# A change to a kernel

A Trainium2 kernel in raw Bass. Each change is traced through the code before it is run; then its result is given, and at the end why.

## The inputs

From the reference program:

~~~python
kernel_name = 'mk_decoder_postln_d2_seqx_r4_7ba172'
~~~

The reference program's inputs, by name, type and shape:

~~~text
x: float32 [8, 256, 256]
ctx_1024: float32 [8, 256, 256]
mask_BxS2_if1: int32 [8, 256]
L0_attn_wq: float32 [256, 256]
L0_attn_wk: float32 [256, 256]
L0_attn_wv: float32 [256, 256]
L0_attn_wg: float32 [256, 256]
L0_attn_wo: float32 [256, 256]
L0_attn_ln_w: float32 [256]
L0_attn_ln_b: float32 [256]
L0_xattn_Wq: float32 [256, 256]
L0_xattn_Wk: float32 [256, 256]
L0_xattn_Wv: float32 [256, 256]
L0_xattn_Wo: float32 [256, 256]
L0_ffn_norm_w: float32 [256]
L0_ffn_router_w: float32 [256, 8]
L0_ffn_w1: float32 [8, 256, 512]
L0_ffn_w3: float32 [8, 256, 512]
L0_ffn_w2: float32 [8, 512, 256]
L1_attn_WQ: float32 [256, 256]
L1_attn_WK: float32 [256, 256]
L1_attn_WV: float32 [256, 256]
L1_attn_WO: float32 [256, 256]
L1_xattn_Wq: float32 [256, 256]
L1_xattn_bq: float32 [256]
L1_xattn_Wk: float32 [256, 256]
L1_xattn_bk: float32 [256]
L1_xattn_Wv: float32 [256, 256]
L1_xattn_bv: float32 [256]
L1_xattn_Wp: float32 [256, 256]
L1_xattn_bp: float32 [256]
L1_ffn_gate_w: float32 [8, 256]
L1_ffn_gate_b: float32 [8]
L1_ffn_w1: float32 [8, 256, 256]
L1_ffn_b1: float32 [8, 256]
L1_ffn_w3: float32 [8, 256, 256]
L1_ffn_b3: float32 [8, 256]
L1_ffn_w2: float32 [8, 256, 256]
L1_ffn_b2: float32 [8, 256]
L1_ffn_ws1: float32 [512, 256]
L1_ffn_bs1: float32 [512]
L1_ffn_ws3: float32 [512, 256]
L1_ffn_bs3: float32 [512]
L1_ffn_ws2: float32 [256, 512]
L1_ffn_bs2: float32 [256]
~~~

## The kernel

This version passes the check below. Parts that the changes do not touch are left out, as marked.

~~~python
from contextlib import ExitStack
import numpy as np
import concourse.bass as bass
from concourse import mybir
F32 = mybir.dt.float32
BF16 = mybir.dt.bfloat16
F16 = mybir.dt.float16
I32 = mybir.dt.int32
ALU = mybir.AluOpType
ACT = mybir.ActivationFunctionType
AX = mybir.AxisListType
P = 128
NB = 8
S = 256
D = 256
H = 16
HD = D // H
KC = D // P
TPB = S // P
NT = NB * TPB
# ... lines 21 to 24 left out
PAD = 32
# ... lines 26 to 34 left out
class Ring:
    def __init__(self, psum, first, full, drained):
        self.psum, self.first, self.full_s, self.drained_s = psum, first, full, drained
        self.n = len(full)
        self.base = [0] * self.n
        self.tasks, self.per = {}, [0] * self.n
# ... lines 41 to 61 left out
    def wait_full(self, eng, name, i=0):
        eng.wait_ge(self.full_s[self.tasks[name][0]], self.count(name, i) + 1)
# ... lines 64 to 74 left out
class Steps:
    def __init__(self, eng, sem, base=0, per=0, i=0):
        self.eng, self.sem, self.base, self.per, self.i, self.n = eng, sem, base, per, i, 0
    def __call__(self, ins):
        self.n += 1
        ins.then_inc(self.sem, 1)
        self.eng.wait_ge(self.sem, self.base + self.n + self.per * self.i)
# ... lines 82 to 89 left out
class Banks:
    def __init__(self, psum, full, drained):
        self.psum, self.full_s, self.drained_s = psum, full, drained
        self.n = len(full)
        self.next, self.count, self.last = 0, [0] * self.n, [None] * self.n
        self.parts = {}
# ... lines 96 to 109 left out
    def at(self, name, half=0):
# ... lines 111 to 121 left out
    def filled(self, ins, name, half=0):
        ins.then_inc(self.full_s[self.at(name, half)[0]], 1)
    def wait_full(self, eng, name, half=0):
        k, count, _ = self.at(name, half)
        eng.wait_ge(self.full_s[k], count)
    def drained(self, ins, name, half=0):
        ins.then_inc(self.drained_s[self.at(name, half)[0]], 1)
# ... lines 129 to 132 left out
class Chain:
    def __init__(self, eng, sem, base):
        self.eng, self.sem, self.n = eng, sem, base
    def __call__(self, ins):
        self.n += 1
        ins.then_inc(self.sem, 1)
    def wait(self):
        self.eng.wait_ge(self.sem, self.n)
STRIPS = 4
ROWS = P // STRIPS
PASSES = 3
# ... lines 144 to 152 left out
    R, name = g.banks, ("U", b, n)
# ... lines 154 to 164 left out
def max_scores(pe, g, b, n):
    R, name = g.banks, ("U", b, n)
    q, k = g.queries(b), g.keys(b)
    for c, e in [(n, 0), (n, 1)] if n < KC else [(0, 0), (0, 1), (1, 0), (1, 1)]:
        for r in range(STRIPS):
            if n < KC:
                last = pe.matmul(R.strip(name, r)[:, S * e:S * (e + 1)], q[rows_of(r), c, e, P:S], k[rows_of(r), c, :], start=False, stop=True, skip_group_check=True)
            else:
                at = P * (2 * c + e)
                last = pe.matmul(R.strip(name, r)[:, at:at + P], q[rows_of(r), c, e, 0:P], k[rows_of(r), c, 0:P], start=False, stop=True, skip_group_check=True)
            if e == 1 and c == min(n, KC - 1) and r % 2:
                R.filled(last, name, r // 2)
def weight_scores(pe, g, b, n):
    R, name = g.banks, ("W", b, n)
# ... lines 179 to 182 left out
    for r in range(STRIPS):
# ... lines 184 to 186 left out
        else:
            pe.matmul(R.strip(name, r).rearrange("p (e q) -> p e q", e=4), g.TWO[rows_of(r), :], g.MT[rows_of(r), :, P:S],
                      start=True, stop=False, skip_group_check=True)
    for c in [n] if n < KC else range(KC):
        for r in range(STRIPS):
            if n < KC:
                last = pe.matmul(R.strip(name, r).rearrange("p (e q) -> p e q", e=2), k[rows_of(r), c, 0:P], q[rows_of(r), c, :, :], start=False, stop=True, skip_group_check=True)
            else:
                last = pe.matmul(R.strip(name, r)[:, S * c:S * (c + 1)].rearrange("p (e q) -> p e q", e=2), k[rows_of(r), c, P:S], q[rows_of(r), c, :, P:S],
# ... lines 196 to 198 left out
def later_weights(pool, g, b, n, half):
    g.banks.wait_drained(pool, ("W", b, n), half)
# ... lines 201 to 209 left out
def shifts(pe, g, b):
    R, name = g.banks, ("M", b)
# ... lines 212 to 214 left out
    for q in range(STRIPS):
        for t in range(TPB):
            last = pe.transpose(bank[:, S * q + P * t:S * q + P * (t + 1)], g.MP[:, t, STRIPS * q:STRIPS * (q + 1), :].rearrange("p r k -> p (r k)"), g.IDENTB[:])
    R.filled(last, name)
def value_products(pe, g, name, v, pt):
    R, c = g.banks, name[2]
    R.wait_free(pe, name)
    bank = R.bank(name)
    for e in range(2):
        for r in range(STRIPS):
            pe.matmul(bank[rows_of(r), S * e:S * (e + 1)], v[:, 0, slot_of(c, e, r), :], pt[:, c, r, S * e:S * (e + 1)], start=True, stop=False)
        for r in range(STRIPS):
            at = P * (2 * c + e)
            last = pe.matmul(bank[rows_of(r), S * e + P:S * (e + 1)], v[:, 1, slot_of(c, e, r), :], pt[:, KC, r, at:at + P], start=False, stop=True)
    R.filled(last, name)
def softmax_values(pe, g, b, c):
    R = g.banks
    for n in (c, KC):
        pe.wait_ge(g.weights_masked[n], 2 * (g.attended + b + 1))
    value_products(pe, g, ("sO", b, c), g.values(b), g.PTS)
def tokens_outputs(pe, g, name, source, o):
    R, (_, b, t) = g.banks, name
# ... lines 237 to 239 left out
    for q in range(STRIPS):
        last = pe.transpose(R.bank(name)[:, P * q:P * (q + 1)], o[:, q, P * t:P * (t + 1)], g.IDENT[:])
    R.filled(last, name)
def first_features(pe, g, name, w, xT):
    R = g.banks
    R.wait_free(pe, name)
    for o in range(KC):
        for c in range(KC):
            last = pe.matmul(R.bank(name)[:, S * o:S * (o + 1)], w[:, c, P * o:P * (o + 1)], xT[:, c, :], start=(c == 0), stop=(c == KC - 1))
    R.filled(last, name)
def first_tokens(pe, g, name, w, xT):
    R = g.banks
# ... lines 252 to 256 left out
def transposed(pe, g, name, src, ident):
    R = g.banks
    R.wait_free(pe, name)
    bank = R.bank(name) if ident is g.IDENT else R.bank(name).bitcast(BF16)
    for c in range(KC):
        for t in range(TPB):
            last = pe.transpose(bank[:, S * c + P * t:S * c + P * (t + 1)], src[:, t, P * c:P * (c + 1)], ident[:])
    R.filled(last, name)
def copy_bank(act, g, name, dst, narrow=False):
    R = g.banks
    R.wait_full(act, name)
    src = R.bank(name).bitcast(BF16)[:, 0:KC * S] if narrow else R.bank(name)
    R.drained(act.activation(dst, src.rearrange("p (c t) -> p c t", c=KC), ACT.Copy), name)
def copy_values(act, g, name, dst):
    R = g.banks
    R.wait_full(act, name)
    R.drained(act.activation(dst[:, :, :, 0:HD], R.bank(name).rearrange("p (t h d) -> p t h d", t=TPB, h=H), ACT.Copy), name)
def copy_queries(act, g, name, dst):
    R = g.banks
# ... lines 276 to 280 left out
    R = g.banks
    R.wait_full(act, ("M", b))
    R.drained(act.activation(g.MT[:].rearrange("p q t -> p (q t)"), R.bank(("M", b)).bitcast(BF16), ACT.Copy), ("M", b))
def exponents(act, g, b, n, half):
    R, name = g.banks, ("W", b, n)
# ... lines 286 to 293 left out
    R, name = g.banks, ("U", b, n)
# ... lines 295 to 301 left out
    R.drained(dve.tensor_reduce(dst, src, AX.X, ALU.max, negate=True), name, half)
def split_maxima(dve, chain, g, b):
    for n in range(PASSES):
# ... lines 305 to 311 left out
def divide_tokens(dve, chain, g, b):
    R = g.banks
    for t in range(TPB):
        R.wait_full(dve, ("OY", b, t))
        bank = R.bank(("OY", b, t)).rearrange("p (s k) -> p s k", s=H)
        chain(dve.reciprocal(g.RC[:, t, :].unsqueeze(2), bank[:, :, HD:HD + 1]))
    chain.wait()
    for t in range(TPB):
        bank = R.bank(("OY", b, t)).rearrange("p (s k) -> p s k", s=H)
        R.drained(dve.tensor_tensor(g.YS[:, t, :].rearrange("p (s d) -> p s d", s=H), bank[:, :, 0:HD],
                                    g.RC[:, t, :].unsqueeze(2).broadcast_to([P, H, HD]), ALU.mult), ("OY", b, t))
# ... lines 323 to 351 left out
def tenants_0():
# ... lines 353 to 357 left out
    for turn in range(NB + 5):
# ... lines 359 to 367 left out
        if b4 is not None:
            names += [("W", b4, 1)]
        if b3 is not None:
            names += [("xQ", b3)]
        if b4 is not None:
            names += [("W", b4, 0)]
# ... lines 374 to 389 left out
        if b4 is not None:
            names += [("sO", b4, 1)]
# ... lines 392 to 397 left out
        if b0 is not None:
            names += [("G", b0), ("K", b0)]
        if b2 is not None:
            names += [("rP", b2)]
        if b1 is not None:
            names += [("rO", b1, 0)]
        if b3 is not None:
            names += [("M", b3)]
        if b4 is not None:
            names += [("sO", b4, 0)]
        if b1 is not None:
            names += [("rO", b1, 1)]
        if b3 is not None:
            names += [("W", b3, 2)]
# ... lines 412 to 417 stand in the diff
    WREF, KREF, VREF, GREF, OREF = range(5)
    R.plan(tenants_0(), 0)
    g.hidden = lambda b: g.CP[:, b, :]
    g.queries = lambda b: g.QS[b % 2]
    g.keys = lambda b: g.KS[:, b, :, :]
    g.values = lambda b: g.VS[:, b, :, :, :]
    g.padded = True
    with nc.Block() as block:
        @block.sync
        def _(sp):
            for b in range(NB):
                sp.dma_start(X[:, TPB * b:TPB * (b + 1), :], dram["x"][b].rearrange("(t p) d -> p t d", p=P)).then_inc(g.x_loaded[b], 16)
            for b in range(NB):
# ... lines 431 to 436 stand in the diff
            pool.memset(g.HALF[:], -0.5).then_inc(g.pool_step, 1)
            pool.memset(g.VS[:], 0.0).then_inc(g.cleared, 1)
            pool.wait_ge(g.cleared, 1)
            pool.memset(g.VS[:, :, :, :, HD:HD + 1], 1.0).then_inc(g.cleared, 1)
            pool.dma_start(g.MASKI[:], dram["mask"].partition_broadcast(P)).then_inc(g.mask_loaded, 16)
            pool.wait_ge(g.xvar_ready, 1)
            pool.tensor_tensor(g.XRSTD[:], g.XVE[:], g.HALF[:, 0:NB], ALU.pow).then_inc(g.xrstd_ready, 1)
            pool.wait_ge(g.loaded["lnwb"], 16)
            def gates(b):
                R.wait_drained(pool, ("G", b))
                for t in range(TPB):
                    pool.tensor_tensor(g.BG[b % 2][:, t, :], g.SG[b % 2][:, t, :], g.LNWB[:, 1, :], ALU.mult)
                for t in range(TPB):
                    last = pool.tensor_tensor(g.SG[b % 2][:, t, :], g.SG[b % 2][:, t, :], g.LNWB[:, 0, :], ALU.mult)
                last.then_inc(g.gates_made, 1)
            def causal(b, n, half):
                R.wait_drained(pool, ("T", b, n), half)
                r = 2 * half
                if n < KC:
                    pt = g.PTR[:, n, r:r + 2, :].rearrange("p r (e q) -> p (r e) q", e=2)[:, :, 0:P]
                    pool.affine_select(out=pt, in_=pt, compare_op=ALU.is_ge, fill=0.0, base=0, pattern=[[0, 4], [1, P]], channel_multiplier=-1).then_inc(g.masked[n], 1)
                else:
                    for k in range(2):
                        pt = g.PTR[:, n, r + k, :].rearrange("p (e q) -> p e q", e=4)
# ... lines 461 to 494 left out
        def _(act):
            for name, t in (("wq5", g.WF), ("ident", g.IDENT), ("identb", g.IDENTB), ("deck", g.DECK), ("decq", g.DECQ), ("pair", g.PAIR), ("hiddenb", g.HIDB),
                            ("two", g.TWO), ("lnwb", g.LNWB)):
                act.dma_start(t[:], dram[name].partition_broadcast(P) if name == "lnwb" else dram[name]).then_inc(g.loaded[name], 16)
                if name == "wq5":
                    for n in "kv":
                        act.dma_start(g.W[n][:], dram["a0" + n]).then_inc(g.context_w_loaded, 16)
            for n in "qo":
                act.dma_start(g.W[n][:], dram["a0" + n]).then_inc(g.attn_w_loaded, 16)
            def context(b):
                copy_bank(act, g, ("xK", b), g.KS[:, b, :, :])
                copy_values(act, g, ("xV", b), g.VS[:, b, :, :, :])
# ... lines 507 to 511 left out
            def inputs(b):
                if b:
                    R.wait_full(act, ("V", b - 1))
                copy_bank(act, g, ("xq", b), g.XQT[:], narrow=True)
            def values(b):
                R.wait_full(act, ("V", b))
                for t in range(TPB):
                    last = act.activation(g.VR[:, t, :, 0:HD], R.bank(("V", b))[:, D * t:D * (t + 1)].rearrange("p (h d) -> p h d", h=H), ACT.Copy,
# ... lines 520 to 526 left out
            def decayed(b, n, half):
                R.wait_full(act, ("T", b, n), half)
                R.drained(act.activation(g.PTR[:, n, 2 * half:2 * half + 2, :], R.pair(("T", b, n), half), ACT.Copy), ("T", b, n), half)
            def retained(b, t):
# ... lines 531 to 534 left out
                R.drained(act.activation(g.Y[:, t, :].rearrange("p (h d) -> p h d", h=H), R.bank(name).rearrange("p (h d) -> p h d", h=H)[:, :, 0:HD], ACT.Copy,
                                         scale=g.CVG[b % 4][:, t, 0:1]), name)
            for turn in range(NB + 5):
# ... lines 538 to 550 left out
                if b4 is not None:
                    copy_bank(act, g, ("sO", b4, 1), g.OTS[:, 2:4, :])
# ... lines 553 to 556 left out
                if b1 is not None:
                    copy_bank(act, g, ("rO", b1, 0), g.OTR[:, 0:2, :])
                    copy_bank(act, g, ("rO", b1, 1), g.OTR[:, 2:4, :])
                if b4 is not None:
                    copy_bank(act, g, ("sO", b4, 0), g.OTS[:, 0:2, :])
# ... lines 562 to 583 left out
        def _(dve):
# ... lines 585 to 590 left out
            chain(dve.memset(g.VR[:], 0.0))
# ... lines 592 to 635 left out
            def quantised_input(b):
                level(dve, chain, g.XN[:], g.INV[:], g.XS[:])
                cvg = g.CVG[b % 4]
                chain(dve.tensor_scalar(g.XQ[:], g.XN[:], MAGIC, None, ALU.subtract))
# ... lines 640 to 642 left out
            def decayed_keys(b):
# ... lines 644 to 647 left out
                R.drained(dve.tensor_tensor(g.KR[:], R.bank(("K", b)).rearrange("p (c t) -> p c t", c=KC), g.DECK[:], ALU.mult), ("K", b))
            def decayed_queries(b):
# ... lines 650 to 653 left out
                wide = R.bank(("Q", b)).rearrange("p (c t) -> p c t", c=KC).unsqueeze(2).broadcast_to([P, KC, 2, S])
                R.drained(dve.tensor_tensor(g.QR[:], wide, g.DECQ[:], ALU.mult), ("Q", b))
# ... lines 656 to 713 left out
            def key_masks():
# ... lines 715 to 723 left out
                dve.tensor_tensor(g.CP[:, :, 2 * P:SC], pad[:, :, P:S], own, ALU.add).then_inc(g.pad_ready, 1)
# ... lines 725 to 769 left out
        def _(pe):
            pe.sem_inc(g.pv_done, WEIGHTS)
            g.ring.free_all(pe)
            def context(b):
                pe.wait_ge(g.context_loaded[b % CTX], 16 * (b // CTX + 1))
                first_features(pe, g, ("xK", b), g.W["k"], g.CT[b % CTX])
                first_tokens(pe, g, ("xV", b), g.W["v"], g.CT[b % CTX])
            def project_features(name, w):
                R.wait_drained(pe, ("xq", name[1]))
                R.wait_free(pe, name)
                for o in range(KC):
                    for c in range(KC):
                        at = D * w + P * o
                        last = pe.matmul(R.bank(name)[:, S * o:S * (o + 1)], WQB[:, c, at:at + P], g.XQT[:, c, :], start=(c == 0), stop=(c == KC - 1))
# ... lines 784 to 791 left out
            def retention_scores(b, n):
# ... lines 793 to 797 left out
                for c in [n] if n < KC else range(KC):
                    for r in range(STRIPS):
                        rows = rows_of(r)
                        if n < KC:
                            last = pe.matmul(R.strip(name, r), g.KR[rows, c, 0:P], g.QR[rows, c, :, :].rearrange("p e q -> p (e q)"), start=True, stop=True)
                        else:
                            last = pe.matmul(R.strip(name, r)[:, S * c:S * (c + 1)].rearrange("p (e q) -> p e q", e=2), g.KR[rows, c, P:S], g.QR[rows, c, :, P:S], start=True, stop=True)
                        if c == min(n, KC - 1) and r % 2:
                            R.filled(last, name, r // 2)
            def retention_values(b, c):
# ... lines 808 to 810 left out
                value_products(pe, g, ("rO", b, c), g.VR, g.PTR)
            def input_transposes(b):
                pe.wait_ge(g.xq_ready, b + 1)
                transposed(pe, g, ("xq", b), g.XQ, g.IDENTB)
# ... lines 815 to 824 left out
            def softmax_queries(b):
                R.wait_drained(pe, ("XT", b))
                first_features(pe, g, ("xQ", b), g.W["q"], g.XT)
# ... lines 828 to 838 left out
            def outputs(b):
                R.wait_drained(pe, ("OT", b))
                first_tokens(pe, g, ("xO", b), g.W["o"], g.OTT)
# ... lines 842 to 854 left out
            for turn in range(NB + 5):
                b0, b1, b2, b3, b4, b5 = stages(turn, 6)
                if b5 is not None:
                    tokens_outputs(pe, g, ("OY", b5, 0), "sO", g.OTS)
                    tokens_outputs(pe, g, ("OY", b5, 1), "sO", g.OTS)
                if b2 is not None:
                    tokens_outputs(pe, g, ("rY", b2, 0), "rO", g.OTR)
                    tokens_outputs(pe, g, ("rY", b2, 1), "rO", g.OTR)
# ... lines 863 to 876 left out
                if b1 is not None:
                    project_tokens(("V", b1), ("xq", b1), VREF, g.XQT)
# ... lines 879 to 903 left out
                if b0 is not None:
                    project_tokens(("G", b0), ("xq", b0), GREF, g.XQT)
# ... lines 906 to 922 left out
def settle(eng, g):
    eng.sem_inc(g.settled, 1)
E = 8
TILES = 2 * NT + E - 1
XSLOTS = 4
PEELED = 3
SCATTER_LAG = 6
BT = 4
BLOCKS = NT // BT
QUARTERS = 4
QT = NT // QUARTERS
def moe_layer(nc, g, dram, out, layer):
    with ExitStack() as scope:
        def ab(name, shape, dt=F32):
# ... lines 937 to 948 stand in the diff
        else:
            g.BCOL = ab("BCOL", [P, E, 2 * FH // P])
        for turn in range(2 - layer):
            with ExitStack() as buffers:
                route_buffers(nc, g, buffers, layer, turn)
                route_tokens(nc, g, dram, layer, turn)
            with ExitStack() as buffers:
                tile_buffers(nc, g, buffers, layer)
# ... lines 957 to 963 stand in the diff
        return scope.enter_context(nc.sbuf_tensor(f"{name}_{g.moe}", shape, dt))
    g.ZNT = ab("ZNT", [P, KC, NT * P]) if layer else g.NORMED_T
    if turn:
        room = ab("ROOM", [P, 4 * QT * D])
        g.SQUARES = room[:].rearrange("p (t d) -> p t d", t=NT)
        g.places = quarter_places(room[:]) + quarter_places(g.NORMED.rearrange("p t d -> p (t d)"))
    g.TMAX, g.LOGIT, g.SCORE = ab("TMAX", [P, NT]), ab("LOGIT", [P, NT, E]), ab("SCORE", [P, NT, E])
    g.RANK, g.LEFT, g.TOP = ab("RANK", [P, NT, E]), ab("LEFT", [P, NT, E]), ab("TOP", [P, NT])
    g.CHOSEN, g.BOTH = ab("CHOSEN", [P, 2, NT, E]), ab("BOTH", [P, NT, E], BF16)
    g.PAIRS, g.SUMS = ab("PAIRS", [P, 2, NT, E]), ab("SUMS", [P, 2, NT])
    g.TOTAL, g.TILE, g.UPTO, g.CUM, g.BASE = ab("TOTAL", [P, E]), ab("TILE", [P, E]), ab("UPTO", [P, E, E]), ab("CUM", [P, E]), ab("BASE", [P, E])
    g.PLACE, g.PF, g.PJ = ab("PLACE", [P, NT, E]), ab("PF", [P, 2, NT]), ab("PJ", [P, 2, NT])
    g.PJH, g.PSH = ab("PJH", [P, 2, NT], F16), ab("PSH", [P, 2, NT], F16)
    g.ROW1, g.ROWS1, g.NONE = ab("ROW1", [P, TILES]), ab("ROWS1", [P, TILES]), ab("NONE", [P, TILES])
    g.OJ = ab("OJ", [P, 2, TILES, NT], F16)
    g.OS = room[:, 0:P * NT].bitcast(F16).rearrange("p (n s t) -> p n s t", n=2, t=NT) if turn else ab("OS", [P, 2, P, NT], F16)
    g.LE, g.ENDED = ab("LE", [P, TILES, E]), ab("ENDED", [P, TILES])
# ... lines 981 to 985 left out
    else:
        g.W1, g.W3, g.W2 = ab("W1", [P, KC * 4 * P]), ab("W3", [P, KC * 4 * P]), ab("W2", [P, 4 * D])
        g.HT = [ab(f"HT{u}", [P, 4, 4 * P]) for u in range(2)]
        g.SL, g.BIAS, g.CW = ab("SL", [P, RING, 4 * P]), ab("BIAS", [P, 2, 4]), ab("CW", [P, NT, E + 1])
        g.B2, g.CWT = ab("B2", [E + 1, D]), ab("CWT", [E + 1, NT * P])
def quarter_places(room):
    room = room.rearrange("p (k n t d) -> p k n t d", k=2, n=2, t=QT)
    return [room[:, k, :, :, :] for k in range(2)]
def tile_buffers(nc, g, scope, layer):
    def ab(name, shape, dt=F32):
        return scope.enter_context(nc.sbuf_tensor(f"{name}_{g.moe}", shape, dt))
# ... lines 997 to 999 left out
    g.BT, g.WCUR = ab("BT", [P, 2, 2 * g.FC]), place[:, 0:2 * KC * 2 * g.FH].rearrange("p (k c n) -> p k c n", k=2, c=KC)
    if layer == 1:
        g.places = quarter_places(place[:]) + quarter_places(ab("PLACE_H", [P, 4 * QT * D])[:])
ROUTE_CONST = E * E + E + P + 2 * TILES + NT
def route_constants():
    rows = [np.tril(np.ones((E, E))).reshape(-1), E - np.arange(E), np.arange(P), np.arange(TILES), NT * P + 1 + np.arange(TILES) % 2]
    same = np.tile(np.concatenate(rows), (P, 1))
    token = np.arange(NT)[None, :] * P + np.arange(P)[:, None] + 1
    return np.concatenate([same, token], axis=1).astype(np.float32)
PLACE_STEPS = 8, 3
def route_tokens(nc, g, dram, layer, turn):
    R, X = g.ring, g.X
    k = g.moe + 1
    first_load = layer == 1 or turn == 0
    FC = 4
# ... lines 1015 to 1034 left out
    const = iter(np.cumsum([0, E * E, E, P, TILES, TILES, NT]))
    at = next(const)
    parts = []
    for end in const:
        parts.append(g.CONST[:, at:end])
        at = end
    upto, order, row_number, tile_number, spare_row, token = parts
    upto = upto.rearrange("p (a b) -> p a b", a=E)
    each, pairs = [P, NT, E], [P, 2, NT, E]
# ... lines 1044 to 1085 left out
    def gates(dve, step):
        step(dve.reciprocal(g.TMAX[:], g.TMAX[:]))
        for n in range(2):
            step(dve.tensor_tensor(g.GATE[n][:], g.SUMS[:, n, :], g.TMAX[:], ALU.mult))
        if layer == 0:
            step(dve.tensor_tensor(g.TOP[:], g.GATE[0][:], g.GATE[1][:], ALU.add))
            step(dve.tensor_scalar(g.TOP[:], g.TOP[:], 1e-9, None, ALU.add))
            step(dve.reciprocal(g.TOP[:], g.TOP[:]))
            for n in range(2):
                step(dve.tensor_tensor(g.GATE[n][:], g.GATE[n][:], g.TOP[:], ALU.mult))
    def place_pairs(dve, step):
        R.wait_full(dve, ("count",))
        bank = R.bank(("count",))
        step(dve.tensor_reduce(g.TOTAL[:], bank[:, NT * E:2 * NT * E].rearrange("p (t e) -> p e t", e=E), AX.X, ALU.add))
# ... lines 1100 to 1104 left out
        step(dve.tensor_tensor(g.UPTO[:], upto, g.TILE[:].unsqueeze(1).broadcast_to([P, E, E]), ALU.mult))
# ... lines 1106 to 1110 left out
        R.drained(dve.scalar_tensor_tensor(g.PLACE[:], g.BASE[:].unsqueeze(1).broadcast_to(each), float(P), bank[:, 0:NT * E].rearrange("p (t e) -> p t e", e=E), ALU.mult, ALU.add), ("count",))
# ... lines 1112 to 1135 left out
        wide = [P, TILES, E]
# ... lines 1137 to 1140 left out
        step(dve.tensor_scalar(g.EXP[:], g.ENDED[:], float(E - 1), None, ALU.min))
        yield
    def make_lists(dve, step):
        first, second = (R.bank(("index", n))[:, 0:TILES] for n in range(2))
        for n in range(2):
            R.wait_full(dve, ("index", n))
        step(dve.tensor_copy(g.ROW1[:], first))
        step(dve.tensor_tensor(g.ROWS1[:], g.ROW1[:], second, ALU.add))
        dve.tensor_scalar(g.IDX[:], g.ROWS1[:], 1.0, 0.0, ALU.subtract, ALU.max).then_inc(g.idx_ready, 1)
        R.drained(dve.tensor_scalar(g.ROW1[:], first, 0.0, float(NT * P), ALU.is_equal, ALU.mult), ("index", 0))
# ... lines 1151 to 1184 left out
    def count(pe):
# ... lines 1186 to 1189 left out
        pe.matmul(bank[:, NT * E:2 * NT * E], g.TRIB[:, 1, :], both, start=True, stop=True)
        pe.matmul(bank[:, 0:NT * E], g.TRIB[:, 0, :], both, start=True, stop=True)
        for by in range(1, NT):
            last = pe.matmul(bank[:, E * by:NT * E], g.TRIB[:, 1, :], both[:, 0:E * (NT - by)], start=False, stop=True, skip_group_check=True)
        R.filled(last, ("count",))
    def shared_tensor(pe):
        def output(n):
            R.wait_all_drained(pe, [("h3", n, f) for f in range(FC)])
            for p in range(BT // 2):
                R.wait_free(pe, ("o", n, p))
                for t in range(2):
# ... lines 1201 to 1203 left out
                    at = (BT * n + 2 * p + t) * P
                    last = pe.matmul(R.bank(("o", n, p))[:, D * t:D * (t + 1)], g.CWT[:, at:at + P], g.B2[:], start=False, stop=True)
# ... lines 1206 to 1208 left out
        for n in range(BLOCKS):
            for f in range(FC):
                for which, wt in (("h1", g.W1), ("h3", g.W3)):
                    R.wait_free(pe, (which, n, f))
                    for c in range(KC):
                        at = (c * FC + f) * P
                        last = pe.matmul(R.bank((which, n, f)), wt[:, at:at + P], g.ZNT[:, c, BT * P * n:BT * P * (n + 1)], start=(c == 0), stop=(c == KC - 1))
                    R.filled(last, (which, n, f))
            if n == 0:
                count(pe)
                pe.wait_ge(g.gates_ready, 1)
                for b in range(BLOCKS):
                    R.wait_free(pe, ("gT", b))
                    for t in range(BT):
                        last = pe.transpose(R.bank(("gT", b))[0:E + 1, P * t:P * (t + 1)], g.CW[:, BT * b + t, 0:E + 1], g.IDENT[:])
# ... lines 1224 to 1231 left out
    with nc.Block(no_gpsimd_drain=True) as block:
        @block.sync
        def _(sp):
            if first_load:
                sp.dma_start(g.RW[:], dram[f"router_{layer}"]).then_inc(g.router_loaded, 16)
                if layer == 1:
                    sp.dma_start(g.ROW[:], dram["gate_b"].partition_broadcast(P)).then_inc(g.router_loaded, 16)
                sp.dma_start(g.CONST[:], dram["route"]).then_inc(g.router_loaded, 16)
                sp.dma_start(g.TRIB[:], dram["earlier"]).then_inc(g.router_loaded, 16)
                if layer == 0:
                    sp.dma_start(g.NORMW[:], dram["normw"]).then_inc(g.router_loaded, 16)
            if layer == 1:
                sp.dma_start(g.BIAS[:], dram["bshared"]).then_inc(g.bias_loaded, 16)
                sp.dma_start(g.B2[:], dram["b2"]).then_inc(g.bias_loaded, 16)
                for t, name in ((g.W1, "ws1"), (g.W3, "ws3"), (g.W2, "ws2")):
# ... lines 1247 to 1253 stand in the diff
                    store_rows(sp, X, b)
            if first_load:
                for e in range(E):
                    load(e)
            if turn:
                token_loads(sp, g, 0)
            sp.wait_ge(g.rows_stored, k * BLOCKS * 16)
        @block.gpsimd
        def _(pool):
            if layer == 0:
                for b in range(BLOCKS):
                    tiles = slice(BT * b, BT * (b + 1))
                    pool.wait_ge(g.squares_ready, (k - 1) * BLOCKS + b + 1)
                    pool.tensor_tensor(g.TRSTD[:, tiles], g.SQ[:, tiles], g.TPOW[:, tiles], ALU.pow).then_inc(g.rms_ready, 1)
# ... lines 1268 to 1277 left out
        def _(act):
# ... lines 1279 to 1300 left out
            if layer == 1:
                act.wait_ge(g.bias_loaded, 48)
                for n in range(BLOCKS):
                    for f in range(FC):
                        at = n * FC + f
                        R.wait_full(act, ("h1", n, f))
                        R.drained(act.activation(g.SL[:, at % RING, :], R.bank(("h1", n, f)), ACT.Silu, bias=g.BIAS[:, 0, f:f + 1]), ("h1", n, f))
                    if n == 0:
                        for b in range(BLOCKS):
                            R.wait_full(act, ("gT", b))
                            R.drained(act.activation(g.CWT[:, BT * P * b:BT * P * (b + 1)], R.bank(("gT", b))[0:E + 1, :], ACT.Copy), ("gT", b))
        @block.vector
        def _(dve):
# ... lines 1314 to 1320 left out
            def router_weights():
                dve.wait_ge(g.router_loaded, (4 if layer == 0 else 8) * 16)
                if layer == 0:
                    dve.tensor_tensor(g.RWN[:, :, 0:E], g.RW[:], g.NORMW[:].unsqueeze(2).broadcast_to([P, KC, E]), ALU.mult).then_inc(g.rwn_ready, 1)
                else:
                    dve.tensor_copy(g.RWN[:, :, 0:E], g.RW[:]).then_inc(g.rwn_ready, 1)
# ... lines 1327 to 1344 left out
            by_block = [P, BLOCKS, BT, E]
            scores = R.bank(("lt",)).rearrange("p (t b e) -> p b t e", t=BT, b=BLOCKS)[:, :, :, 0:E]
# ... lines 1347 to 1357 left out
            if layer == 1:
# ... lines 1359 to 1363 left out
                dve.tensor_tensor(g.CW[:, :, 0:E], g.SCORE[:], g.BOTH[:], ALU.mult).then_inc(g.gates_ready, 1)
# ... lines 1365 to 1397 left out
def token_loads(sp, g, r):
    sp.wait_ge(g.y_free, XSLOTS + (r + 1) * TILES)
    for k, (first, end) in enumerate(PIECES):
        q, t = divmod(first, QT)
        for n in range(2):
            at = (NT * n + first) * P
            sp.dma_start(g.places[q][:, n, t:t + end - first, :], g.y_dram[at:at + (end - first) * P, :].rearrange("(t p) d -> p t d", p=P)).then_inc(g.g_loaded[k], 16)
def token_sums(dve, g, step, r, q):
    X = g.X
    for k, (first, end) in enumerate(PIECES):
        if first // QT == q:
            dve.wait_ge(g.g_loaded[k], (r + 1) * 32)
            for t in range(first, end):
                last = dve.scalar_tensor_tensor(X[:, t, :], g.places[q][:, 0, t - QT * q, :], g.GATE[0][:, t:t + 1], X[:, t, :], ALU.mult, ALU.add)
            step(last)
            for t in range(first, end):
                last = dve.scalar_tensor_tensor(X[:, t, :], g.places[q][:, 1, t - QT * q, :], g.GATE[1][:, t:t + 1], X[:, t, :], ALU.mult, ALU.add)
# ... lines 1415 to 1430 left out
def quarter_normalised(dve, g, layer, q):
    X = g.X
# ... lines 1433 to 1437 left out
def expert_tiles(nc, g, dram, out, layer, turn):
    X, FH, FC = g.X, g.FH, g.FC
# ... lines 1440 to 1443 left out
    assert LOOPED % XSLOTS == 0 and XSLOTS % 2 == 0 and PEELED >= 2
# ... lines 1445 to 1460 left out
    with nc.Block(no_gpsimd_drain=True) as block:
# ... lines 1462 to 1495 left out
        def _(sp):
            if layer == 0 and turn == 1:
                sp.wait_ge(g.t_full, base + 2 * XSLOTS)
                for n in "kvqo":
                    sp.dma_start(g.W[n][:], dram["a1" + n]).then_inc(g.one_loaded, 16)
                for name, t in (("rowmask", g.RM), ("block", g.BLK)):
                    sp.dma_start(t[:], dram[name]).then_inc(g.one_loaded, 16)
                sp.dma_start(g.LB[:], dram["linb"].partition_broadcast(P)).then_inc(g.one_loaded, 16)
                for n in "qkvp":
                    sp.dma_start(g.LW[n][:], dram["l" + n]).then_inc(g.one_loaded, 16)
            if layer == 1:
                token_loads(sp, g, r)
                for j in range(NT // 2):
                    sp.wait_ge(g.final_ready, NT // 2 + j + 1)
                    sp.dma_start(out.rearrange("b (t p) d -> p (b t) d", p=P)[:, 2 * j:2 * j + 2, :], X[:, 2 * j:2 * j + 2, :]).then_inc(g.stored, 16)
                sp.wait_ge(g.stored, 16 * (NT // 2))
        @block.scalar
        def _(act):
# ... lines 1514 to 1523 left out
            def silu(i, c):
# ... lines 1525 to 1527 left out
                if layer == 0:
                    act.activation(g.SLT[:, c % 2, :, :].rearrange("p f t -> p (f t)"), H1[c % 2][:, 0:FH], ACT.Silu).then_inc(g.silu_ready, 1)
# ... lines 1530 to 1550 left out
        def _(dve):
            def weights(i, c):
# ... lines 1553 to 1560 left out
                dve.tensor_copy(g.WCUR[:, c % 2, :, :].rearrange("p c n -> p (c n)"), g.WA[:, bass.ds(e, 1), :, :].rearrange("p a c n -> p (a c n)")).then_inc(g.w_ready, 1)
            def hidden(i, c):
# ... lines 1563 to 1566 left out
                if layer == 0:
                    dve.tensor_tensor(g.HH[:, c % 2, :, :].rearrange("p f t -> p (f t)"), H3[c % 2][:, 0:FH], g.SLT[:, c % 2, :, :].rearrange("p f t -> p (f t)"), ALU.mult).then_inc(g.hh_ready, 1)
# ... lines 1569 to 1577 left out
            dve.wait_ge(g.w_loaded, (layer + 1) * 2 * E * 16)
# ... lines 1579 to 1588 left out
        def _(pe):
            def expert(i, c):
                return pe.value_load(g.EXP[0:1, bass.ds(tile(i, c), 1)], min_val=0, max_val=E - 1)
            def weights(w, e, c, n0, n1):
# ... lines 1593 to 1628 left out
            pe.wait_ge(g.w_loaded, (layer + 1) * 2 * E * 16)
# ... lines 1630 to 1679 left out
def attention_block_1(nc, g, dram):
    R, X = g.banks, g.X
# ... lines 1682 to 1691 left out
    with nc.Block() as block:
        @block.sync
        def _(sp):
            token_loads(sp, g, 1)
            for b in range(NB):
                if b >= SLOTS:
                    R.wait_full(sp, ("lV", b - SLOTS))
                    R.wait_full(sp, ("lK", b - SLOTS))
                sp.dma_start(g.CT[b % SLOTS][:], dram["ctxT"][b]).then_inc(g.ctx_loaded[b % SLOTS], 16)
# ... lines 1701 to 1900 left out
        def _(pe):
            pe.wait_ge(g.one_loaded, 11 * 16)
            def projected(first, name, w):
                R.wait_drained(pe, ("XT", name[1]))
                first(pe, g, name, w, g.XT)
# ... lines 1906 to 1909 left out
            def outputs(b):
                R.wait_drained(pe, ("OT", b))
                first_tokens(pe, g, ("xO", b), g.W["o"], g.OTT)
# ... lines 1913 to 1922 left out
            def linear_context(name, w):
                pe.wait_ge(g.ctx_loaded[name[1] % SLOTS], 16 * (name[1] // SLOTS + 1))
                first_tokens(pe, g, name, w, g.CT[name[1] % SLOTS])
# ... lines 1926 to 1951 left out
            for turn in range(NB + 5):
                b0, b1, b2, b3, b4, b5 = stages(turn, 6)
                if b1 is not None:
                    projected(first_features, ("K", b1), g.W["k"])
# ... lines 1956 to 1958 left out
                if b1 is not None:
                    projected(first_tokens, ("V", b1), g.W["v"])
                if b3 is not None:
                    tokens_outputs(pe, g, ("OY", b3, 1), "sO", g.OTS)
                    tokens_outputs(pe, g, ("OY", b3, 0), "sO", g.OTS)
# ... lines 1964 to 1985 left out
                if b0 is not None:
                    projected(first_features, ("Q", b0), g.W["q"])
# ... lines 1988 to 2010 left out
def build(nc, dram, out):
    with ExitStack() as ctx:
        g = Buffers()
        def sb(name, shape, dt=F32):
            return ctx.enter_context(nc.sbuf_tensor(name, shape, dt))
        def sem(name):
            return ctx.enter_context(nc.semaphore(name))
        def slots(name, shape, dt=F32):
            return [sb(f"{name}{s}", shape, dt) for s in range(SLOTS)]
        psum = ctx.enter_context(nc.psum_tensor("psum", [P, 8, 512], F32))
# ... lines 2021 to 2026 left out
        g.context_loaded, g.context_w_loaded = [sem(f"context_loaded{k}") for k in range(CTX)], sem("context_w_loaded")
# ... lines 2028 to 2030 left out
        g.one_loaded = sem("one_loaded")
# ... lines 2032 to 2048 left out
        g.masked, g.weights_masked = [sem(f"masked{n}") for n in range(PASSES)], [sem(f"weights_masked{n}") for n in range(PASSES)]
# ... lines 2050 to 2068 left out
        g.w_loaded = sem("w_loaded")
        g.shared_loaded = sem("shared_loaded")
        g.rows_stored = sem("rows_stored")
        g.chosen_ready = sem("chosen_ready")
        g.onehot_ready = sem("onehot_ready")
        g.t_full, g.t_drained = sem("t_full"), sem("t_drained")
        g.h1_full, g.h3_full, g.o_full = sem("h1_full"), sem("h3_full"), sem("o_full")
        g.silu_ready, g.hb_ready, g.hh_ready, g.w_ready = sem("silu_ready"), sem("hb_ready"), sem("hh_ready"), sem("w_ready")
        g.y_ready, g.y_free, g.g_used = sem("y_ready"), sem("y_free"), sem("g_used")
        g.xs_loaded = [sem(f"xs_loaded{n}") for n in range(XSLOTS)]
        g.y_stored = [sem(f"y_stored{n}") for n in range(XSLOTS)]
        g.g_loaded, g.idx_ready = [sem(f"g_loaded{n}") for n in range(len(PIECES))], sem("idx_ready")
        g.pv_base, g.o_base, g.rstd_base, g.exp_base = WEIGHTS, 1, 0, 0
        g.moe = g.scopes = 0
# ... lines 2083 to 2101 stand in the diff
    def part(size):
        nonlocal at
        at += size
        return shared[:, at - size:at]
    g.W = {n: part(KC * D).rearrange("p (c d) -> p c d", c=KC) for n in "qkvo"}
    g.LW = {n: part(KC * D).rearrange("p (c d) -> p c d", c=KC) for n in "qkvp"}
    g.LB, g.BLK, g.RM = part(4 * D).rearrange("p (n d) -> p n d", n=4), part(P), part(2 * HPC).rearrange("p (n h) -> p n h", n=2)
def linear_buffers(nc, g, scope):
# ... lines 2110 to 2115 stand in the diff
    g.CT = [ab(f"CT{k}", [P, KC, S]) for k in range(SLOTS)]
    g.stats = {kind: statistics(g, ab, kind) for kind in ("one", "two")}
    g.LT, g.QXT, g.LOT = (ab(n, [P, KC, S]) for n in ("LT", "QXT", "LOT"))
    g.KE, g.QE, g.QN, g.YL, g.YP = (ab(n, [P, TPB, D]) for n in ("KE", "QE", "QN", "YL", "YP"))
    g.XP = [ab(f"XP{p}", [P, TPB, D]) for p in range(2)]
    g.GK, g.GQ = ab("GK", [P, TPB * H]), ab("GQ", [P, TPB * H])
    g.VA, g.KVS = [ab(f"VA{p}", [P, TPB, KC, P + 1]) for p in range(2)], ab("KVS", [P, KC, P + HPC])
    g.DI = ab("DI", [P, TPB, KC, HPC])
def statistics(g, ab, kind):
    s = Buffers()
    s.parts, s.mean, s.var, s.root = ab("PARTS" + kind, [P, TPB, 6]), ab("MEAN" + kind, [P, TPB, 2]), ab("VAR" + kind, [P, TPB]), ab("ROOT" + kind, [P, TPB])
    s.var_ready, s.root_ready, s.used = g.var_done[kind], g.root_done[kind], 0
    return s
def softmax_buffers(g, ab):
    g.QS = [ab(f"QS{p}", [P, KC, 2, S]) for p in range(2)]
    g.XB = [ab(f"XB{p}", [P, TPB, D]) for p in range(3)]
    g.MX, g.MP, g.MT = ab("MX", [P, TPB, KC, 2, STRIPS]), ab("MP", [P, TPB, H, ROWS], BF16), ab("MT", [P, STRIPS, S], BF16)
    g.LATE = ab("LATE", [P, NB * S])
    g.OTS = g.LATE[:, 0:STRIPS * S].rearrange("p (q t) -> p q t", q=STRIPS)
    g.OTT = g.LATE[:, STRIPS * S:STRIPS * S + KC * S].rearrange("p (c t) -> p c t", c=KC)
    g.YS = g.LATE[:, STRIPS * S + KC * S:NB * S].rearrange("p (t d) -> p t d", t=TPB)
    g.YF, g.RC, g.XT = ab("YF", [P, TPB, D]), ab("RC", [P, TPB, H]), ab("XT", [P, KC, S])
# ... lines 2138 to 2156 stand in the diff
    g.XST, g.XMV, g.XMU = ab("XST", [P, NB, TPB, 6]), ab("XMV", [P, NB, 2]), ab("XMU", [P, NB, 2])
    g.SG, g.BG = ([ab(f"{n}{p}", [P, TPB, D]) for p in range(2)] for n in ("SG", "BG"))
# ... lines 2159 to 2165 stand in the diff
    g.MASKI = g.LATE.bitcast(I32)
SHARED = max(PASSES * STRIPS * 2 * S, KC * 5 * D + NB * S)
def layouts(a):
    def chunks(w):
        return np.ascontiguousarray(w.reshape(-1, P, w.shape[-1]).transpose(1, 0, 2))
    f = np.float32
    m = {"x": a["x"], "ctxT": np.ascontiguousarray(a["ctx_1024"].reshape(NB, S, KC, P).transpose(0, 3, 2, 1)),
         "mask": np.ascontiguousarray(a["mask_BxS2_if1"].reshape(-1))}
    m["maskT"] = np.ascontiguousarray(a["mask_BxS2_if1"].reshape(NB, TPB, P).transpose(2, 0, 1))
    order = slot_features()
    m["wq5"] = np.concatenate([chunks(a["L0_attn_w" + n].T) for n in "qk"] + [chunks(a["L0_attn_w" + n].T[:, order]) for n in "vg"] + [chunks(a["L0_attn_wo"].T[order])], axis=2)
    m["lnwb"] = np.stack([a["L0_attn_ln_w"][order], a["L0_attn_ln_b"][order]])
    for n in "qk":
        m["a0" + n] = chunks(a["L0_xattn_W" + n].T)
# ... lines 2180 to 2183 left out
    m["ident"] = np.eye(P, dtype=f)
    m["identb"] = mybir_bf16(np.eye(P, dtype=f))
    head = np.arange(P) // HD
    rows = (head[:, None] == np.arange(HPC)[None, :]).astype(f)
    m["rowmask"] = np.stack([rows, rows * f(-(HD ** -0.5))], axis=1)
    q, k = np.arange(P)[:, None], np.arange(P)[None, :]
    future = np.where(k > q, f(BIG), f(0))
    gamma = (1.0 - np.exp(np.linspace(np.log(1 / 32), np.log(1 / 512), H).astype(f), dtype=f)).astype(np.float64)
    of = gamma[(np.arange(KC)[None, :] * HPC + head[:, None])]
    n = np.arange(S) - S // 2
    parity = (head[:, None] % 2 == np.arange(2)[None, :]).astype(f)
# ... lines 2195 to 2198 left out
    m["two"] = mybir_bf16(np.repeat((np.arange(P) % ROWS < 2).astype(f)[:, None], P, axis=1))
    def experts(ws):
        return np.stack([chunks(w).reshape(P, -1) for w in ws])
    m["wa_0"] = experts(np.concatenate([a["L0_ffn_w1"], a["L0_ffn_w3"]], axis=2))
    m["wb_0"] = experts(a["L0_ffn_w2"])
    m["wa_1"] = experts(np.concatenate([a["L1_ffn_w1"], a["L1_ffn_w3"]], axis=1).transpose(0, 2, 1))
    m["wb_1"] = experts(a["L1_ffn_w2"].transpose(0, 2, 1))
    for n in (1, 2, 3):
        m[f"ws{n}"] = chunks(a[f"L1_ffn_ws{n}"].T).reshape(P, -1)
    m["router_0"], m["normw"] = chunks(a["L0_ffn_router_w"]), np.ascontiguousarray(a["L0_ffn_norm_w"].reshape(KC, P).T)
    m["router_1"], m["gate_b"] = chunks(a["L1_ffn_gate_w"].T), a["L1_ffn_gate_b"]
    m["bshared"] = np.stack([a[f"L1_ffn_bs{n}"].reshape(-1, P) for n in (1, 3)]).transpose(2, 0, 1)
    m["b13"] = np.concatenate([a["L1_ffn_b1"], a["L1_ffn_b3"]], axis=1).reshape(E, -1, P).transpose(2, 0, 1)
    m["b2"] = np.concatenate([a["L1_ffn_b2"], a["L1_ffn_bs2"][None]])
    m["route"] = route_constants()
    m["earlier"] = mybir_bf16(np.stack([np.triu(np.ones((P, P), f), 1), np.ones((P, P), f)], axis=1))
    m["linb"] = np.stack([a["L1_xattn_b" + n] for n in "qkvp"])
# ... lines 2216 to 2219 left out
def mybir_bf16(x):
    return x.astype(mybir.dt.np(BF16))
def kernel(**inputs):
# ... lines 2223 to 2225 left out
    arrays = {k: np.ascontiguousarray(v) for k, v in layouts({k: np.asarray(v) for k, v in inputs.items()}).items()}
    dram = {k: nc.dram_tensor(f"in_{k}", v.shape, mybir.dt.from_np(v.dtype), kind="ExternalInput").ap() for k, v in arrays.items()}
    out = nc.dram_tensor("out", (NB, S, D), F32, kind="ExternalOutput").ap()
    build(nc, dram, out)
    r = run_bass_kernel_spmd(nc, [{f"in_{k}": v for k, v in arrays.items()}], core_ids=[0])
    return r.results[0]["out"]
~~~

## The check

Each version is built for the chip and then run in the instruction-level simulator with its race detector on. The run must end, and the outputs must be finite and agree with the reference within bounds. A version can fail by a data race, a semaphore race, a deadlock, NaN or inf, wrong values, a read of memory that it has not written, or a refusal by the build. The simulator fills memory that was never written with NaN and refuses most reads of bytes that still belong to an earlier tile.

## Change 1, to the kernel above

~~~diff
--- before.py
+++ after.py
@@ -412,6 +412,7 @@
     return names
 MASKS_AT = 2
 CTX = 2
+AHEAD = 0, 2, 3, 4
 EARLY = 8
 def attention_block_0(nc, g, dram):
     R, X, WQB = g.banks, g.X, g.WQB
@@ -431,6 +432,10 @@
                 if b >= CTX:
                     R.wait_full(sp, ("xV", b - CTX))
                 sp.dma_start(g.CT[b % CTX][:], dram["ctxT"][b]).then_inc(g.context_loaded[b % CTX], 16)
+            for c in range(KC):
+                R.wait_full(sp, ("sO", NB - 2, c))
+            for e in AHEAD:
+                sp.dma_start(g.EXPERTS[:, e * 2 * EXPERT // 3:(e + 1) * 2 * EXPERT // 3], dram["wa_0"][e]).then_inc(g.w_loaded, 16)
         @block.gpsimd
         def _(pool):
             pool.dma_start(g.MASKK[:], dram["maskT"]).then_inc(g.mask_loaded, 16)
@@ -937,12 +942,17 @@
             return scope.enter_context(nc.sbuf_tensor(f"{name}_{layer}", shape, dt))
         FH = (512, 256)[layer]
         g.FH, g.FC = FH, FH // P
-        g.WA, g.WB = ab("WA", [P, E, KC, 2 * FH]), ab("WB", [P, E, FH // P, D])
+        if layer == 0:
+            room = Room(g.EXPERTS)
+            g.WA, g.WB = room("WA", [P, E, KC, 2 * FH]), room("WB", [P, E, FH // P, D])
+        else:
+            g.WA, g.WB = ab("WA", [P, E, KC, 2 * FH]), ab("WB", [P, E, FH // P, D])
         g.RW, g.RWN, g.ROW, g.XS = ab("RW", [P, KC, E]), ab("RWN", [P, KC, ROWS]), ab("ROW", [P, E]), ab("XS", [P, XSLOTS, D])
         g.CONST, g.TRIB = ab("CONST", [P, ROUTE_CONST]), ab("TRIB", [P, 2, P], BF16)
         g.ROWN, g.TILEN, g.TOKEN = ab("ROWN", [P, P, NT], F16), ab("TILEN", [P, TILES, NT], F16), ab("TOKEN", [P, NT], F16)
         if layer == 1:
-            token_statistics(g, ab)
+            g.GATE = [ab(f"GATE{n}", [P, NT]) for n in range(2)]
+        token_statistics(g, ab)
         g.IDX, g.SIDX, g.EXP = ab("IDX", [P, TILES], I32), ab("SIDX", [P, TILES], I32), ab("EXP", [P, TILES], I32)
         if layer == 0:
             g.X0, g.NORMW, g.SQ = ab("X0", [P, NT, D]), ab("NORMW", [P, KC]), ab("SQ", [P, NT])
@@ -957,7 +967,6 @@
                 expert_tiles(nc, g, dram, out, layer, turn)
             g.moe += 1
 def token_statistics(g, ab):
-    g.GATE = [ab(f"GATE{n}", [P, NT]) for n in range(2)]
     g.TST, g.TMV, g.TVE, g.TRSTD = ab("TST", [P, NT, 6]), ab("TMV", [P, NT, 2]), ab("TVE", [P, NT]), ab("TRSTD", [P, NT])
 def route_buffers(nc, g, scope, layer, turn):
     def ab(name, shape, dt=F32):
@@ -1247,7 +1256,8 @@
                     sp.dma_start(t[:], dram[name]).then_inc(g.shared_loaded, 16)
                 sp.dma_start(g.BCOL[:], dram["b13"]).then_inc(g.bias_loaded, 16)
             def load(e):
-                sp.dma_start(g.WA[:, e, :, :].rearrange("p c n -> p (c n)"), dram[f"wa_{layer}"][e]).then_inc(g.w_loaded, 16)
+                if layer == 1 or e not in AHEAD:
+                    sp.dma_start(g.WA[:, e, :, :].rearrange("p c n -> p (c n)"), dram[f"wa_{layer}"][e]).then_inc(g.w_loaded, 16)
                 sp.dma_start(g.WB[:, e, :, :].rearrange("p c n -> p (c n)"), dram[f"wb_{layer}"][e]).then_inc(g.w_loaded, 16)
             if layer == 1:
                 for b in range(BLOCKS):
@@ -2083,19 +2093,36 @@
         g.TPOW = sb("TPOW", [P, NT])
         g.rows_dram = nc.dram_tensor("rows", (NT * P, D), F32, kind="Internal").ap()
         g.y_dram = nc.dram_tensor("results", (2 * NT * P + 2, D), F32, kind="Internal").ap()
-        with ExitStack() as scope:
-            setup_buffers(nc, g, scope)
-            attention_block_0(nc, g, dram)
         with ExitStack() as weights:
             shared_buffers(nc, g, weights)
-            moe_layer(nc, g, dram, out, 0)
+            with ExitStack() as experts:
+                g.EXPERTS = experts.enter_context(nc.sbuf_tensor("EXPERTS", [P, E * EXPERT], F32))
+                with ExitStack() as scope:
+                    setup_buffers(nc, g, scope)
+                    attention_block_0(nc, g, dram)
+                moe_layer(nc, g, dram, out, 0)
             with ExitStack() as scope:
                 linear_buffers(nc, g, scope)
                 attention_block_1(nc, g, dram)
         moe_layer(nc, g, dram, out, 1)
+EXPERT = 3 * KC * 512
+class Room:
+    def __init__(self, region, first=0):
+        self.region, self.at = region, first
+    def __call__(self, name, shape, dt=F32):
+        size = int(np.prod(shape[1:])) // (1 if dt == F32 else 2)
+        part = self.region[:, self.at:self.at + size]
+        assert self.at + size <= self.region.shape[1], name
+        self.at += size
+        part = part if dt == F32 else part.bitcast(dt)
+        if len(shape) == 2:
+            return part
+        names = "abcd"[:len(shape) - 1]
+        return part.rearrange(f"p ({' '.join(names)}) -> p {' '.join(names)}", **{n: k for n, k in zip(names, shape[1:])})
 def shared_buffers(nc, g, scope):
     shared = scope.enter_context(nc.sbuf_tensor("SHARED_01", [P, 2 * NT * D], F32))
-    token_statistics(g, lambda name, shape: scope.enter_context(nc.sbuf_tensor(name + "_01", shape, F32)))
+    g.SHARED_01 = shared
+    g.GATE = [scope.enter_context(nc.sbuf_tensor(f"GATE{n}_01", [P, NT], F32)) for n in range(2)]
     g.NORMED = shared[:, 0:NT * D].rearrange("p (t d) -> p t d", t=NT)
     g.NORMED_T = shared[:, NT * D:2 * NT * D].rearrange("p (c t) -> p c t", c=KC)
     at = 0
@@ -2110,6 +2137,7 @@
     def ab(name, shape, dt=F32):
         return scope.enter_context(nc.sbuf_tensor(name + "_1", shape, dt))
     softmax_buffers(g, ab)
+    token_statistics(g, lambda name, shape: ab(name + "_N", shape))
     g.places = quarter_places(ab("PLACE_I", [P, 4 * QT * D])[:]) + quarter_places(ab("PLACE_J", [P, 4 * QT * D])[:])
     g.PTS = ab("PTS", [P, PASSES, STRIPS, 2 * S])
     g.KS, g.VS = [ab(f"KS{p}", [P, KC, S]) for p in range(2)], [ab(f"VS{p}", [P, TPB, H, PAD]) for p in range(2)]
@@ -2138,19 +2166,21 @@
 def setup_buffers(nc, g, scope):
     def ab(name, shape, dt=F32):
         return scope.enter_context(nc.sbuf_tensor(name, shape, dt))
-    g.W = {n: ab(f"W{n}", [P, KC, D]) for n in "qkvo"}
+    room, other = Room(g.EXPERTS), Room(g.SHARED_01)
+    g.KS, g.VS = room("KS", [P, NB, KC, S]), room("VS", [P, NB, TPB, H, PAD])
+    g.PTR = room("PTR", [P, PASSES, STRIPS, 2 * S])
+    g.KR, g.QR, g.VR = room("KR", [P, KC, S]), room("QR", [P, KC, 2, S]), room("VR", [P, TPB, H, PAD])
+    g.W = {n: room(f"W{n}", [P, KC, D]) for n in "qkvo"}
     softmax_buffers(g, ab)
-    g.KS, g.VS, g.CT = ab("KS", [P, NB, KC, S]), ab("VS", [P, NB, TPB, H, PAD]), [ab(f"CT{k}", [P, KC, S]) for k in range(CTX)]
+    g.CT = [room(f"CT{k}", [P, KC, S]) for k in range(CTX)]
+    g.LNWB, g.XQ, g.XQT = room("LNWB", [P, 2, D]), other("XQ", [P, TPB, D], BF16), other("XQT", [P, KC, S], BF16)
+    shared, g.OTR, g.DECK = other("SHARED", [P, SHARED]), other("OTR", [P, STRIPS, S]), other("DECK", [P, KC, S])
     g.stats = {kind: statistics(g, ab, kind) for kind in ("y", "z", "mid", "out")}
-    g.XQ, g.XQT = ab("XQ", [P, TPB, D], BF16), ab("XQT", [P, KC, S], BF16)
     g.WQB = ab("WQB", [P, KC, 5 * D], BF16)
-    g.DECK, g.DECQ = ab("DECK", [P, KC, S]), ab("DECQ", [P, KC, 2, S])
-    g.LNWB = ab("LNWB", [P, 2, D])
+    g.DECQ = ab("DECQ", [P, KC, 2, S])
     g.ONES, g.MEAN = ab("ONES", [P, P]), ab("MEAN", [P, P])
     g.CP = ab("CP", [P, NB, SC], BF16)
     g.PADK, g.MASKK = ab("PADK", [P, NB, TPB]), ab("MASKK", [P, NB, TPB], I32)
-    g.PTR = ab("PTR", [P, PASSES, STRIPS, 2 * S])
-    g.KR, g.QR, g.VR, g.OTR = ab("KR", [P, KC, S]), ab("QR", [P, KC, 2, S]), ab("VR", [P, TPB, H, PAD]), ab("OTR", [P, STRIPS, S])
     (g.WS, g.IW, g.SW, g.XM2, g.XVE, g.XRSTD, g.INV, g.XS, g.IW3) = (ab(n, [P, k])
         for n, k in (("WS", 5), ("IW", 5), ("SW", 5), ("XM2", NB), ("XVE", NB), ("XRSTD", NB), ("INV", TPB), ("XS", TPB), ("IW3", 3)))
     g.CVG = [ab(f"CVG{p}", [P, TPB, 3]) for p in range(4)]
@@ -2159,7 +2189,6 @@
     g.Y, g.ZQ, g.ZQT = ab("Y", [P, TPB, D]), ab("ZQ", [P, TPB, D], BF16), ab("ZQT", [P, KC, S], BF16)
     g.M2, g.ZMU, g.ZINV, g.ZS, g.CZ = ab("M2", [P, 1]), ab("ZMU", [P, 2]), ab("ZINV", [P, TPB]), ab("ZS", [P, TPB]), ab("CZ", [P, TPB])
     g.XN = ab("XN", [P, TPB, D])
-    shared = ab("SHARED", [P, SHARED])
     g.PTS = shared[:, 0:PASSES * STRIPS * 2 * S].rearrange("p (n r q) -> p n r q", n=PASSES, r=STRIPS)
     g.WF = shared[:, 0:KC * 5 * D].rearrange("p (c w) -> p c w", c=KC)
     g.PADN = shared[:, KC * 5 * D:KC * 5 * D + NB * S]
~~~

### Trace

1. Diff, hunk by hunk.
 - `AHEAD = 0, 2, 3, 4` is a new constant.
 - SP in block 0 gains two `wait_full` on `("sO", 6, c)` and four DMAs into `g.EXPERTS`, on `w_loaded`.
 - `moe_layer`: for layer 0, WA and WB become views of `g.EXPERTS`; GATE is made for layer 1 only; `token_statistics` is called for both layers.
 - `token_statistics` loses GATE.
 - `load(e)` skips WA for the AHEAD experts in layer 0.
 - `build` now calls `shared_buffers` first, then allocates EXPERTS, then calls `setup_buffers`. `Room` is new.
 - `shared_buffers` keeps SHARED_01 and makes GATE.
 - `linear_buffers` makes its own statistics.
 - `setup_buffers` puts KS, VS, PTR, KR, QR, VR, W, CT, LNWB into EXPERTS, and XQ, XQT, SHARED, OTR, DECK into SHARED_01.

2. Do the rooms fit? EXPERT = 3·2·512 = 3072 floats, so EXPERTS holds 24576. The cursor runs: KS 4096, VS to 12288, PTR to 18432, KR to 18944, QR to 19968, VR to 20992, four W of 512 to 23040, CT to 24064, LNWB to 24576. That is exactly full. SHARED_01 holds 8192: XQ 256, XQT to 512, SHARED (6144) to 6656, OTR to 7680, DECK to 8192. `assert self.at + size <= self.region.shape[1]` holds on both. In the MoE, WA takes 16384 and WB takes 8192, 24576 in all.

3. Does space grow in block 0? 98304 bytes leave setup and 98304 come as EXPERTS; 32768 leave and 32768 come as SHARED_01. GATE adds 2·64 bytes. The growth is small, so it likely fits.

4. Do the early loads hit live data? Expert e covers floats 2048e to 2048(e+1). Expert 0 covers KS batches 0 to 3 (512 each). Experts 2, 3, 4 cover 4096 to 10240, which is VS batches 0 to 5 (1024 each). The last read of VS 5 is the PE matmuls of `("sO", 5, c)`. SP waits for `("sO", 6, 0)` and `("sO", 6, 1)`, whose fills sit on later matmuls, and the Trainium skill's TensorE page says that matmuls complete in program order. KS 0 to 3 are read by scores whose weights precede those products. The ACT writes of KS and VS and the pool memset precede the reads. VS 6 and 7 lie in expert 5 and KS 4 to 7 in expert 1, both left out of AHEAD. This place holds.

5. Does `w_loaded` still reach its waits? Layer 0: 4 early + 4 late WA + 8 WB = 16 loads, 256. The waits ask `(layer + 1) * 2 * E * 16` = 256, the full total, so no partial count is trusted. Layer 1 adds 16 loads, 512. Correct.

6. Are the late loads safe against block 0 tenants? WA 1, 5, 6, 7 and all of WB are issued in the route block, after block 0's `nc.Block()` has ended. They cover PTR, KR, QR, VR, W, CT and LNWB, which only block 0 used in the printed lines.

7. Do the statistics and GATE survive? GATE_01 lives in the `weights` scope through layer 0's MoE and attention block 1, where `token_sums` reads it. `token_statistics` is renewed in each phase. Whether attention block 1 reads a TRSTD left over from the MoE is in lines left out; the printed lines show no such read.

8. Which attributes do both `shared_buffers` and `setup_buffers` set? `shared_buffers` sets `g.W = {n: part(KC * D)... for n in "qkvo"}`. `setup_buffers` has `g.W = {n: room(f"W{n}", [P, KC, D]) for n in "qkvo"}`. Before the change setup ran first, so `g.W` ended as views of SHARED_01. Now `shared_buffers` runs first, and setup overwrites `g.W` with EXPERTS floats 20992 to 23040. LW, LB, BLK and RM are not overwritten. Does a later line bring `g.W` back? The printed lines of `moe_layer`, `tile_buffers` and `linear_buffers` assign none. `linear_buffers` sets KS, VS, PTS, CT and others anew, not W.

9. Who uses `g.W` next? `expert_tiles`, layer 0, turn 1, on SP: `sp.wait_ge(g.t_full, base + 2 * XSLOTS)`, then `sp.dma_start(g.W[n][:], dram["a1" + n]).then_inc(g.one_loaded, 16)` for k, v, q, o. The destination is Wq at 20992 to 21504, Wk to 22016, Wv to 22528, Wo to 23040. WB begins at 16384 with 1024 per expert: expert 4 is 20480 to 21504, expert 5 is 21504 to 22528, expert 6 is 22528 to 23552. So the DMAs write half of expert 4's second matrix, all of expert 5's and half of expert 6's.

10. Is WB finished with by then? The wait is for t_full at base + 8, so about 8 of 39 tiles have been transposed. WB is loaded once only (`first_load` is false at turn 1), and the remaining tiles of this turn need it. The index comes from `g.EXP` through `value_load`; later tiles belong to later experts. The exact lines of the WB matmul are left out, but WB is the second-layer weight of `wb_0` and WCUR copies only WA, so the remaining tiles' reads have to come from WB itself. No printed wait makes PE wait for `one_loaded` in `expert_tiles`, nor makes SP wait for the last WB read. The DMAs and those reads are unordered. In the old layout the destination was SHARED_01, free at that point.

11. What follows in attention block 1? EXPERTS leaves its scope, and `linear_buffers` allocates over that space. `projected(first_features, ("K", b1), g.W["k"])` then reads bytes of the freed tensor that new buffers (CT, statistics, PTS or the like) may own and overwrite. This gives wrong values or stale reads as well, but later than step 10.

12. Are the new operands legal? `Room` slices partition-wide and rearranges the free dimension only; bf16 parts use `bitcast`, with sizes halved to whole words. VS has five dims, four names from "abcd". Nothing is refused on this ground.

13. Weighing. The rooms, early loads and counts hold. The rebinding of `g.W` is certain on every schedule: four DMAs write live second-layer expert weights mid-turn, unordered with PE's reads of experts 4 to 6. With the race detector on, that should be met first. Wrong values are the second possibility; reads of a freed tensor's bytes come third. The forecast is a data race in layer 0's second expert pass. A left-out line that restores `g.W` is the only escape, and the old code had no need of one.

Verdict before the run: it fails with a data race (chance of passing: 5 in 100).

### Result

The version failed with a data race.

~~~text
RaceCondition: Single-core race (core 0)
READ(EXPERTS) without proper synchronization with prior op WRITE(EXPERTS) that updates one_loaded to 48, but this READ only waited on one_loaded >= 0. The prior op is SDMA packets on HWDGE queue of SP (qSPDynamicHW) engines 0,1,2,3,4,5,6,7,8,9,10,11,12,13,14,15 (#48 on engine 0).
Prior Instruction I-7001 :  SP DMACopy out=[dt.float32@EXPERTS_set+20992:[[24576, 128], [1, 512]]] in=[dt.float32@in_a1q_set:[[512, 128], [1, 512]]] queue=qSPDynamicHW mode=Copy oob_is_err=True cce_op=AluOpType.bypass single_packet=False ant_dge_precooked=True  update:S[one_loaded]+=16
Current Instruction I-7548 :  PE Matmult out=[dt.float32@psum_set+3072:[[4096, 128], [1, 256]]] in=[dt.float32@EXPERTS_set:R[PE_tmp_7546][[24576, 128], [1, 256]], dt.float32@HH_1_set+256:[[1024, 128], [1, 128]]] start_tensor_calc=False stop_tensor_calc=False tile_size=(128, 128) tile_position=(0, 0) 
~~~

## Trying a fix

Steps 8 to 10 found this fault: I-7001 is the "q" load of `"a1" + n`, at EXPERTS 20992 with one_loaded 48, inside expert 4's WB, which PE's I-7548 reads. The repair must return `g.W` to its SHARED_01 views after block 0.

~~~diff
--- before.py
+++ after.py
@@ -2099,6 +2099,8 @@
                 g.EXPERTS = experts.enter_context(nc.sbuf_tensor("EXPERTS", [P, E * EXPERT], F32))
                 with ExitStack() as scope:
+                    later = g.W
                     setup_buffers(nc, g, scope)
                     attention_block_0(nc, g, dram)
+                    g.W = later
                 moe_layer(nc, g, dram, out, 0)
             with ExitStack() as scope:
~~~

Block 0 keeps its EXPERTS weights, and the four loads of `expert_tiles` again go to SHARED_01, as before the change, where attention block 1 reads them. No count or space total changes. LW, LB, BLK and RM were never rebound. What remains is a fault that this race hid, such as a left-out reader of token statistics across phases or an early load over live data; neither shows in the printed lines. A pass is likely. Chance of passing: 88 in 100.

The patched version passed the check.

The pass confirms that restoring `g.W` removes the race and that no second fault stood behind it in the check; the patched version was not run on a chip. The patch cures the fault and adds no wait. It gives up neither the early loads nor the shared rooms. No other printed attribute needs the same repair. The message does not name the expert that I-7548 reads: its offset is `R[PE_tmp_7546]`.

## Why change 1 failed

The deciding rule is that a DMA and another engine's access to the same bytes are ordered only by waits, explicit drains or barriers that lead back to the completion of the earlier one, or of an instruction known to complete after it, as the waits of step 4 do. The Trainium skill's DMA page puts the landing of the data at the full completion count. Before the change, `shared_buffers` bound `g.W` last, so these loads never touched the expert weights. On a chip, attention weights would overwrite expert weights that later tiles multiply by.

The trace in hindsight. Step 8 decided it by finding two bindings of `g.W`; step 9 placed the four destinations correctly.

Step 6 is false in "which only block 0 used in the printed lines": `g.W` is also the target of the `"a1" + n` loads in `expert_tiles`, as step 9 shows. Its list also omits KS 4 to 7 and VS 6 and 7, which late WA loads cover.

Step 10 rests on left-out lines for the WB matmul and for what `t_full` counts ("about 8 of 39 tiles"). Its "free at that point" about SHARED_01 is likewise unproved by printed lines. The message settles that PE reads EXPERTS unordered with the load.

Step 11, the use of `g.W` after EXPERTS is released, was never reached by a run; in the patched version `g.W` lies in SHARED_01 by then.

To carry over. When a change reorders functions that set attributes on one shared object, list each attribute that both set, here `g.W`, and follow the last binding to every later DMA destination and read, including those in later phases.
